# Projection moved to the head of each slot on PE and ACT, with a new PSUM bank rotation for the projection tiles and an earlier first transpose of the block-inverse seed

A Trainium2 kernel in raw Bass, reviewed for correctness before it was run.

## The reference

~~~python
import numpy as np
import jax
import jax.numpy as jnp
def _softmax(x, axis=-1):
    return jax.nn.softmax(x, axis=axis)
def _gelu(x):
    return jax.nn.gelu(x, approximate=True)
def _silu(x):
    return jax.nn.silu(x)
def _sigmoid(x):
    return jax.nn.sigmoid(x)
def _layernorm(x, axis=-1, eps=1e-05):
    m = jnp.mean(x, axis=axis, keepdims=True)
    v = jnp.var(x, axis=axis, keepdims=True)
    return (x - m) / jnp.sqrt(v + eps)
def _scatter_add(tgt, idx, src, axis=0):
    return tgt.at[idx].add(src)
def _segment_sum(src, seg, n):
    return jax.ops.segment_sum(src, seg, n)
kernel_name = 'mk_seq_postln_d1_jaxref_r8_36180f'
def setup_inputs(seed: int=0):
    np.random.seed(seed)
    _w = jnp.asarray
    def _L0_attn_setup():
        import jax, jax.numpy as jnp
        import numpy as np
        B, T, D = (2, 256, 128)
        HEAD_DIM, N_HEADS, N_HH, HEAD_V_DIM, CONV_SIZE = (128, 8, 3, 128, 4)
        def _short_conv(x, w):
            cs = w.shape[-1]
            t = x.shape[1]
            xp = jnp.pad(x, ((0, 0), (cs - 1, 0), (0, 0)))
            y = sum((xp[:, i:i + t, :] * w[:, i] for i in range(cs)))
            return jax.nn.silu(y)
        def _l2norm(x, eps=1e-06):
            return x * jax.lax.rsqrt(jnp.sum(x * x, -1, keepdims=True) + eps)
        def _forward(x, Wq, Wk, Wv, Wb, Wa, A_log, dt_bias, conv_q, conv_k, conv_v, Wg, rms_weight, Wo):
            b, t, _ = x.shape
            h, d, dv, nh = (N_HEADS, HEAD_DIM, HEAD_V_DIM, N_HH)
            q = _short_conv(x @ Wq, conv_q).reshape(b, t, h, d)
            k = _short_conv(x @ Wk, conv_k).reshape(b, t, nh, h, d).transpose(0, 1, 3, 2, 4)
            v = _short_conv(x @ Wv, conv_v).reshape(b, t, nh, h, dv).transpose(0, 1, 3, 2, 4)
            beta = 2.0 * jax.nn.sigmoid(x @ Wb).reshape(b, t, nh, h).transpose(0, 1, 3, 2)
            g = -jnp.exp(A_log) * jax.nn.softplus(x @ Wa + dt_bias)
            q = _l2norm(q) * d ** (-0.5)
            k = _l2norm(k)
            def step(S, inp):
                qt, kt, vt, bt, gt = inp
                S = S * jnp.exp(gt)[..., None, None]
                for i in range(nh):
                    ki, vi, bi = (kt[:, :, i], vt[:, :, i], bt[:, :, i])
                    kS = jnp.einsum('bhd,bhde->bhe', ki, S)
                    S = S + bi[..., None, None] * (ki[..., None] * (vi - kS)[:, :, None, :])
                o = jnp.einsum('bhd,bhde->bhe', qt, S)
                return (S, o)
            xs = tuple((jnp.moveaxis(a, 1, 0) for a in (q, k, v, beta, g)))
            S0 = jnp.zeros((b, h, d, dv), x.dtype)
            _, o = jax.lax.scan(step, S0, xs)
            o = jnp.moveaxis(o, 0, 1)
            gate = (x @ Wg).reshape(b, t, h, dv)
            o = o * jax.lax.rsqrt(jnp.mean(o * o, -1, keepdims=True) + 1e-05) * rms_weight
            o = o * jax.nn.silu(gate)
            return o.reshape(b, t, h * dv) @ Wo
        key = jax.random.key(seed)
        ks = jax.random.split(key, 16)
        h, d, dv, nh, cs = (N_HEADS, HEAD_DIM, HEAD_V_DIM, N_HH, CONV_SIZE)
        f = lambda k, shape, s=0.02: jax.random.normal(k, shape, jnp.float32) * s
        return {'x': f(ks[0], (B, T, D), 1.0), 'cos': f(ks[1], (T, d), 1.0), 'sin': f(ks[2], (T, d), 1.0), 'Wq': f(ks[3], (D, h * d)), 'Wk': f(ks[4], (D, h * d * nh)), 'Wv': f(ks[5], (D, h * dv * nh)), 'Wb': f(ks[6], (D, h * nh)), 'Wa': f(ks[7], (D, h)), 'A_log': jnp.log(jax.random.uniform(ks[8], (h,), jnp.float32, 0.5, 8.0)), 'dt_bias': f(ks[9], (h,), 0.1), 'conv_q': f(ks[10], (h * d, cs), 0.5), 'conv_k': f(ks[11], (h * d * nh, cs), 0.5), 'conv_v': f(ks[12], (h * dv * nh, cs), 0.5), 'Wg': f(ks[13], (D, h * dv)), 'rms_weight': jnp.ones((dv,), jnp.float32), 'Wo': f(ks[14], (h * dv, D))}
    _L0_attn_in = _L0_attn_setup()
    def _L0_ffn_setup():
        import jax, jax.numpy as jnp
        import numpy as np
        import math
        MAX_NORM = 0.95
        CURVATURE = 1.0
        TOP_K = 2
        EPS = 1e-07
        def _project_to_ball(x):
            norm = jnp.clip(jnp.linalg.norm(x, axis=-1, keepdims=True), EPS, None)
            scale = jnp.where(norm > MAX_NORM, MAX_NORM / norm, jnp.ones_like(norm))
            return x * scale
        key = jax.random.key(seed)
        ks = jax.random.split(key, 8)
        B, N, D, E, F = (2, 256, 128, 8, 512)
        x = jax.random.normal(ks[0], (B, N, D), dtype=jnp.float32)
        c = jax.random.normal(ks[1], (E, D), dtype=jnp.float32)
        centroids = c / jnp.linalg.norm(c, axis=-1, keepdims=True) * 0.5
        Wp = jax.random.normal(ks[2], (D, D), dtype=jnp.float32) * 0.02
        bp = jnp.zeros((D,), dtype=jnp.float32)
        W1 = jax.random.normal(ks[3], (E, D, F), dtype=jnp.float32) * 0.02
        b1 = jnp.zeros((E, F), dtype=jnp.float32)
        W2 = jax.random.normal(ks[4], (E, F, D), dtype=jnp.float32) * 0.02
        b2 = jnp.zeros((E, D), dtype=jnp.float32)
        return {'x': x, 'centroids': centroids, 'Wp': Wp, 'bp': bp, 'W1': W1, 'b1': b1, 'W2': W2, 'b2': b2}
    _L0_ffn_in = _L0_ffn_setup()
    _d = {'L0_attn_x': _L0_attn_in['x'], 'L0_attn_cos': _L0_attn_in['cos'], 'L0_attn_sin': _L0_attn_in['sin'], 'L0_attn_Wq': _L0_attn_in['Wq'], 'L0_attn_Wk': _L0_attn_in['Wk'], 'L0_attn_Wv': _L0_attn_in['Wv'], 'L0_attn_Wb': _L0_attn_in['Wb'], 'L0_attn_Wa': _L0_attn_in['Wa'], 'L0_attn_A_log': _L0_attn_in['A_log'], 'L0_attn_dt_bias': _L0_attn_in['dt_bias'], 'L0_attn_conv_q': _L0_attn_in['conv_q'], 'L0_attn_conv_k': _L0_attn_in['conv_k'], 'L0_attn_conv_v': _L0_attn_in['conv_v'], 'L0_attn_Wg': _L0_attn_in['Wg'], 'L0_attn_rms_weight': _L0_attn_in['rms_weight'], 'L0_attn_Wo': _L0_attn_in['Wo'], 'L0_ffn_centroids': _L0_ffn_in['centroids'], 'L0_ffn_Wp': _L0_ffn_in['Wp'], 'L0_ffn_bp': _L0_ffn_in['bp'], 'L0_ffn_W1': _L0_ffn_in['W1'], 'L0_ffn_b1': _L0_ffn_in['b1'], 'L0_ffn_W2': _L0_ffn_in['W2'], 'L0_ffn_b2': _L0_ffn_in['b2']}
    _x0 = _d['L0_attn_x']
    _d['L0_attn_x'] = jax.random.normal(jax.random.fold_in(jax.random.key(seed), 1), (8, 1024, 128), dtype=_x0.dtype)
    del _x0
    return _d
def reference(L0_attn_x, L0_attn_cos, L0_attn_sin, L0_attn_Wq, L0_attn_Wk, L0_attn_Wv, L0_attn_Wb, L0_attn_Wa, L0_attn_A_log, L0_attn_dt_bias, L0_attn_conv_q, L0_attn_conv_k, L0_attn_conv_v, L0_attn_Wg, L0_attn_rms_weight, L0_attn_Wo, L0_ffn_centroids, L0_ffn_Wp, L0_ffn_bp, L0_ffn_W1, L0_ffn_b1, L0_ffn_W2, L0_ffn_b2):
    def _L0_attn_ref(x, cos, sin, Wq, Wk, Wv, Wb, Wa, A_log, dt_bias, conv_q, conv_k, conv_v, Wg, rms_weight, Wo):
        import jax, jax.numpy as jnp
        import numpy as np
        B, T, D = (2, 256, 128)
        HEAD_DIM, N_HEADS, N_HH, HEAD_V_DIM, CONV_SIZE = (128, 8, 3, 128, 4)
        def _short_conv(x, w):
            cs = w.shape[-1]
            t = x.shape[1]
            xp = jnp.pad(x, ((0, 0), (cs - 1, 0), (0, 0)))
            y = sum((xp[:, i:i + t, :] * w[:, i] for i in range(cs)))
            return jax.nn.silu(y)
        def _l2norm(x, eps=1e-06):
            return x * jax.lax.rsqrt(jnp.sum(x * x, -1, keepdims=True) + eps)
        def _forward(x, Wq, Wk, Wv, Wb, Wa, A_log, dt_bias, conv_q, conv_k, conv_v, Wg, rms_weight, Wo):
            b, t, _ = x.shape
            h, d, dv, nh = (N_HEADS, HEAD_DIM, HEAD_V_DIM, N_HH)
            q = _short_conv(x @ Wq, conv_q).reshape(b, t, h, d)
            k = _short_conv(x @ Wk, conv_k).reshape(b, t, nh, h, d).transpose(0, 1, 3, 2, 4)
            v = _short_conv(x @ Wv, conv_v).reshape(b, t, nh, h, dv).transpose(0, 1, 3, 2, 4)
            beta = 2.0 * jax.nn.sigmoid(x @ Wb).reshape(b, t, nh, h).transpose(0, 1, 3, 2)
            g = -jnp.exp(A_log) * jax.nn.softplus(x @ Wa + dt_bias)
            q = _l2norm(q) * d ** (-0.5)
            k = _l2norm(k)
            def step(S, inp):
                qt, kt, vt, bt, gt = inp
                S = S * jnp.exp(gt)[..., None, None]
                for i in range(nh):
                    ki, vi, bi = (kt[:, :, i], vt[:, :, i], bt[:, :, i])
                    kS = jnp.einsum('bhd,bhde->bhe', ki, S)
                    S = S + bi[..., None, None] * (ki[..., None] * (vi - kS)[:, :, None, :])
                o = jnp.einsum('bhd,bhde->bhe', qt, S)
                return (S, o)
            xs = tuple((jnp.moveaxis(a, 1, 0) for a in (q, k, v, beta, g)))
            S0 = jnp.zeros((b, h, d, dv), x.dtype)
            _, o = jax.lax.scan(step, S0, xs)
            o = jnp.moveaxis(o, 0, 1)
            gate = (x @ Wg).reshape(b, t, h, dv)
            o = o * jax.lax.rsqrt(jnp.mean(o * o, -1, keepdims=True) + 1e-05) * rms_weight
            o = o * jax.nn.silu(gate)
            return o.reshape(b, t, h * dv) @ Wo
        return _forward(x, Wq, Wk, Wv, Wb, Wa, A_log, dt_bias, conv_q, conv_k, conv_v, Wg, rms_weight, Wo)
    def _L0_ffn_ref(x, centroids, Wp, bp, W1, b1, W2, b2):
        import jax, jax.numpy as jnp
        import numpy as np
        import math
        MAX_NORM = 0.95
        CURVATURE = 1.0
        TOP_K = 2
        EPS = 1e-07
        def _project_to_ball(x):
            norm = jnp.clip(jnp.linalg.norm(x, axis=-1, keepdims=True), EPS, None)
            scale = jnp.where(norm > MAX_NORM, MAX_NORM / norm, jnp.ones_like(norm))
            return x * scale
        B, N, D = x.shape
        E = centroids.shape[0]
        x_hyper = _project_to_ball(x @ Wp + bp)
        c_proj = _project_to_ball(centroids)
        x_norm_sq = jnp.sum(x_hyper * x_hyper, axis=-1)
        c_norm_sq = jnp.sum(c_proj * c_proj, axis=-1)
        x_norm_sq = jnp.clip(x_norm_sq, None, 0.99)
        c_norm_sq = jnp.clip(c_norm_sq, None, 0.99)
        dot = jnp.einsum('bnd,ed->bne', x_hyper, c_proj)
        diff_sq = jnp.maximum(x_norm_sq[..., None] + c_norm_sq - 2.0 * dot, 0.0)
        denom = (1.0 - x_norm_sq)[..., None] * (1.0 - c_norm_sq) + EPS
        arg = jnp.clip(1.0 + 2.0 * diff_sq / denom, 1.0 + EPS, None)
        dist = jnp.arccosh(arg)
        routing_logits = -dist / math.sqrt(CURVATURE)
        top_v, top_i = jax.lax.top_k(routing_logits, TOP_K)
        top_w = jax.nn.softmax(top_v, axis=-1)
        comb = jnp.sum(jax.nn.one_hot(top_i, E, dtype=x.dtype) * top_w[..., None], axis=2)
        h = jax.nn.gelu(jnp.einsum('bnd,edf->bnef', x, W1) + b1, approximate=False)
        y = jnp.einsum('bnef,efd->bned', h, W2) + b2
        out = jnp.einsum('bne,bned->bnd', comb, y)
        return out
    x = L0_attn_x
    x = _layernorm(x + _L0_attn_ref(x, L0_attn_cos, L0_attn_sin, L0_attn_Wq, L0_attn_Wk, L0_attn_Wv, L0_attn_Wb, L0_attn_Wa, L0_attn_A_log, L0_attn_dt_bias, L0_attn_conv_q, L0_attn_conv_k, L0_attn_conv_v, L0_attn_Wg, L0_attn_rms_weight, L0_attn_Wo), axis=-1)
    x = _layernorm(x + _L0_ffn_ref(x, L0_ffn_centroids, L0_ffn_Wp, L0_ffn_bp, L0_ffn_W1, L0_ffn_b1, L0_ffn_W2, L0_ffn_b2), axis=-1)
    return x
_drawn_inputs = setup_inputs
def setup_inputs(seed=0):
    import zlib
    import numpy as np
    out = dict(_drawn_inputs(seed))
    spreads = {'L0_attn_rms_weight': (1.0, 0.6),
     'L0_ffn_bp': (0.0, 0.1),
     'L0_ffn_b1': (0.0, 0.45),
     'L0_ffn_b2': (0.0, 0.1)}
    factors = {'L0_attn_Wb': 8.0, 'L0_attn_Wa': 43.089, 'L0_attn_A_log': 4.306, 'L0_attn_dt_bias': 141.49}
    for name, (base, spread) in spreads.items():
        noise = np.random.default_rng([zlib.crc32(name.encode()), seed]).standard_normal(out[name].shape)
        drawn = base * np.exp(spread * noise) if base else spread * noise
        out[name] = jnp.asarray(drawn.astype(out[name].dtype))
    for name, factor in factors.items():
        out[name] = (out[name] * factor).astype(out[name].dtype)
    return out
~~~

## The kernel before

This version passed the check below.

Parts that the change does not touch are left out, as marked.

~~~python
from contextlib import ExitStack
import concourse.bass as bass
from concourse import mybir
ALU = mybir.AluOpType
ACT = mybir.ActivationFunctionType
AX = mybir.AxisListType
F32 = mybir.dt.float32
P = 128
NB, NT = 8, 1024
NHEAD = 8
NHH = 3
TAPS = 4
HALO = TAPS - 1
CT = 32
R = CT * NHH
NSC = NB * NT // P
CPS = P // CT
NCH = NSC * CPS
TILES = NHEAD * (1 + 2 * NHH)
BK = CT
NBK = R // BK
SLOTS = 14
assert SLOTS * CPS == TILES
LH = 4
STEPS = 8
INV_AT = {1: 0, 3: 1, 4: 2, 6: 3, 8: 4, 10: 5, 12: 6, 13: 7}
PIECE = min(512, NCH * NHEAD)
NPC = NCH * NHEAD // PIECE
STAGES = ["W0", "H", "H1", "H2", "W1", "H", "H1", "H2"]
assert len(STAGES) == STEPS
EPS_L2 = 1e-6
EPS_RMS = 1e-5
EPS_LN = 1e-5
NE, FF = 8, 512
FC = NE * FF // P
FT = 512
FQ = FT // P
MAX_NORM = 0.95
def need(eng, sem, value):
    if isinstance(value, int) and value <= 0:
        return
    eng.wait_ge(sem, value)
def known(value, low, high):
    return not isinstance(value, int) or low <= value < high
def over(ap, shape, axis):
    return ap.unsqueeze(axis).broadcast_to(shape)
# ... lines 47 to 81 left out
C_ID, C_AFTER, C_UPTO, C_EARLY, C_FIRST = 0, P, 2 * P, 3 * P, 4 * P
C_MERGE = C_FIRST + BK
C_UNIT = C_MERGE + 2 * BK
C_PERM = C_UNIT + BK
C_SIGN = C_PERM + P
C_KEEP = C_SIGN + 1
C_LOWER = C_KEEP + NSC
C_ALL = C_LOWER + NE * NE
def attention_part(nc, x, Wq, Wk, Wv, Wb, Wa, A_log, dt_bias, conv_q, conv_k, conv_v, Wg, rms_weight, Wo,
                   consts, x1):
    ctx = ExitStack()
    with ctx:
        def sb(name, shape):
            return ctx.enter_context(nc.sbuf_tensor(name, shape, F32))
        def pb(name, shape):
            return ctx.enter_context(nc.psum_tensor(name, shape, F32))
        def sem(name):
            return ctx.enter_context(nc.semaphore(name))
# ... lines 100 to 102 left out
        C = sb("C", [P, C_ALL])
# ... lines 104 to 112 left out
        WQ = sb("WQ", [P, NHEAD, P])
        WK = sb("WK", [P, NHH * NHEAD, P])
        WV = sb("WV", [P, NHH * NHEAD, P])
        WG = sb("WG", [P, NHEAD * P])
        WO = sb("WO", [P, NHEAD, P])
        CWQ = sb("CWQ", [P, NHEAD, TAPS])
        CWK = sb("CWK", [P, NHH * NHEAD, TAPS])
        CWV = sb("CWV", [P, NHH * NHEAD, TAPS])
# ... lines 121 to 124 left out
        BETA = sb("BETA", [P, NCH, NHEAD])
        TAIL = sb("TAIL", [P, NCH, NHEAD])
        HEADD = sb("HEADD", [P, NCH, NHEAD])
        WHOLE = sb("WHOLE", [P, NCH, NHEAD])
        G = TAIL
        pctx = ExitStack()
        with pctx:
            def psb(name, shape):
                return pctx.enter_context(nc.sbuf_tensor(name, shape, F32))
            XL = psb("XL", [P, 2, 4, P])
            XLT = psb("XLT", [P, 2, 4 * P])
            RAW = psb("RAW", [P, 2, 16, CT])
            WALL = psb("WALL", [P, 4, CT])
            AEXP = psb("AEXP", [P, NHEAD])
            DTB = psb("DTB", [P, NHEAD])
            Y = psb("Y", [P, NCH, NHEAD])
            U_ = psb("U_", [P, NCH, NHEAD])
            Z = psb("Z", [P, NCH, NHEAD])
            Z2 = psb("Z2", [P, NCH, NHEAD])
            PXT = pctx.enter_context(nc.psum_tensor("PXT", [P, 2, 512], F32))
            PRW = pctx.enter_context(nc.psum_tensor("PRW", [P, 2, 512], F32))
            PTB = pctx.enter_context(nc.psum_tensor("PTB", [P, 2, 512], F32))
# ... lines 147 to 151 left out
            NLOAD = NB * NT // 512
            flat = lambda t: t[:, :, :].rearrange("p a b -> p (a b)")
            NW = 19
            with nc.Block() as block:
# ... lines 156 to 214 left out
                def _(act):
                    act.wait_ge(w_in, 16 * NW)
                    act.activation(AEXP[:, :], AEXP[:, :], ACT.Exp).then_inc(ta, 1)
                    with act.Fori(0, NLOAD // 2) as t:
                        for b in range(2):
                            n = 2 * t + b
                            act.wait_ge(xlt_ps, n + 1)
                            act.activation(XLT[:, b], PXT[:, b], ACT.Copy).then_inc(xlt_sb, 1)
                            act.wait_ge(raw_sb, n + 1)
                            act.activation(BETA[:, bass.ds(n * 16, 16), :], RAW[:, b, :, 0:NHEAD], ACT.Tanh, scale=0.5).then_inc(bt_sb, 1)
                    act.wait_ge(tv, 1)
                    act.activation(flat(U_), flat(U_), ACT.Exp, scale=-1.0).then_inc(ta, 1)
                    for k in range(3 * NPC):
                        to = (HEADD, TAIL, WHOLE)[k % 3]
# ... lines 229 to 231 left out
                    for k in range(3 * NPC, 4 * NPC):
                        act.wait_ge(tab_ps, k + 1)
                        act.activation(flat(BETA)[:, PIECE * (k - 3 * NPC):PIECE * (k - 3 * NPC) + PIECE], PTB[:, k % 2, 0:PIECE], ACT.Copy).then_inc(tab_sb, 1)
                @block.vector
                def _(dve):
# ... lines 237 to 281 left out
        XR = sb("XR", [P, 2, P])
        XRES = sb("XRES", [P, 2, P])
        XT = sb("XT", [P, 2, HALO + P])
        KQ = sb("KQ", [P, 2, NHEAD, CPS, P])
        VT = sb("VT", [P, 2, NHEAD, CPS, R])
        RING = 7
        CY = sb("CY", [P, RING, P])
        SSR = sb("SSR", [P, CPS, NHEAD])
        SSE = sb("SSE", [P, NHEAD])
        QSE = sb("QSE", [P, CPS, 2])
        RT = sb("RT", [P, NHEAD])
        R2 = sb("R2", [P, NHEAD])
        S1 = sb("S1", [P, NHEAD])
        KDS = sb("KDS", [P, NHEAD])
        GM = sb("GM", [P, CPS, NHEAD, CT])
        EX = sb("EX", [R, CPS, NHEAD, CT])
        E2 = sb("E2", [R, NHEAD, CT])
        EM = sb("EM", [P, NHEAD, P])
        U = sb("U", [R, 2, NHEAD, R])
        UQ = sb("UQ", [P, CPS, NHEAD, CT])
        KD = sb("KD", [R, CPS, NHEAD, P])
        VP = sb("VP", [P, 2, NHEAD, P])
# ... lines 304 to 306 left out
        XB = sb("XB", [R, NHEAD, BK])
        X3 = sb("X3", [R, NHEAD, 2 * BK])
        WB = sb("WB", [R, NHEAD, BK])
        T0 = sb("T0", [R, NHEAD, BK])
        T1 = sb("T1", [R, NHEAD, BK])
        GA = sb("GA", [R, NHEAD, 2 * BK])
        YF = sb("YF", [R, NHEAD, R])
        BZ = sb("BZ", [P, NHEAD, P])
        S = sb("S", [P, NHEAD, P])
        GSIL = sb("GSIL", [P, CPS, 2, P])
        OSB = sb("OSB", [P, CPS, 2, P])
        SSO = sb("SSO", [P, NHEAD])
        FA = sb("FA", [P, NHEAD])
        FB = sb("FB", [P, NHEAD])
        OG = sb("OG", [P, CPS, 2, P])
        OGT = sb("OGT", [P, NHEAD, P])
        YL = sb("YL", [P, P])
        ST = sb("ST", [P, 6])
        MV = sb("MV", [P, 2])
        RS = sb("RS", [P, 1])
        X1 = sb("X1", [P, 2, P])
        spare = sb("spare", [P, 1])
        PP = pb("PP", [P, 3, 512])
        PI = pb("PI", [P, 512])
        PB = pb("PB", [P, 512])
        PA = pb("PA", [P, LH, P])
        PK = pb("PK", [P, NHEAD, P])
        inv = PI[0:R, 0:NHEAD * BK].rearrange("p (h c) -> p h c", h=NHEAD)
        join = PB[0:R, :].rearrange("p (h c) -> p h c", h=NHEAD)
        quad = PB[:, :].rearrange("p (h c) -> p h c", h=4)
        ptile = lambda m: PP[:, m % 3, 0:HALO + P]
        row_bank = lambda l, h: (PA, PK)[l][0:R, h % LH]
        lanes = [slice(0, 4), slice(4, 8)]
        heads = [range(0, 4), range(4, 8)]
        ready, begun = sem("ready"), sem("begun")
        qse_sb = sem("qse_sb")
        xr_in, xres_in, x1_out = sems("xr_in"), sems("xres_in"), sems("x1_out")
        xt_ps, xt_sb, proj_ps, tap0_sb, taps_sb, kqv_sb = (sem(n) for n in (
            "xt_ps", "xt_sb", "proj_ps", "tap0_sb", "taps_sb", "kqv_sb"))
        gm_sb, d_ps, e_sb, kr_ps, ssr_sb, sse_sb, r2_sb, rt_sb, s1_sb, kds_sb, e2_sb, em_sb, kd_sb, kk_ps, u_sb = (
            sem(n) for n in ("gm_sb", "d_ps", "e_sb", "kr_ps", "ssr_sb", "sse_sb", "r2_sb", "rt_sb", "s1_sb", "kds_sb",
                             "e2_sb", "em_sb", "kd_sb", "kk_ps", "u_sb"))
        vr_ps, vp_sb, seed_sb, y1_sb, x1t_sb, x2t_sb, x3t_sb, inv_ps, inv_sb, diag_sb, join_ps, join_sb = (
# ... lines 350 to 356 left out
        READY = 9 + CPS * NHEAD
# ... lines 358 to 368 left out
        def lagged(i, half, m):
            return (i - 1, 1 - half, m + TILES) if m < 0 else (i, half, m)
        def taps_of(m):
            kind, hh, h = tile_of(m)
            return {"q": CWQ[:, h], "k": CWK[:, hh * NHEAD + h], "v": CWV[:, hh * NHEAD + h]}[kind]
# ... lines 374 to 377 left out
        def when(i, c):
            n = 4 * i + c
            ahead, prep, invn, run = n, n - 4, n - 5, n - 6
            return ahead, prep, invn, run, *(known(w, 0, NCH) for w in (ahead, prep, invn, run))
        with nc.Block() as block:
            @block.sync
            def _(sp):
                def rows(i):
                    return xf[bass.ds(i * P, P)] if not isinstance(i, int) else xf[i * P:(i + 1) * P]
                def out_rows(i):
                    return x1[bass.ds(i * P, P)] if not isinstance(i, int) else x1[i * P:(i + 1) * P]
                def program(i, half, c):
                    if c == 0 and known(i + 1, 1, NSC):
                        need(sp, xt_ps, i)
                        sp.dma_start(XR[:, 1 - half], rows((i + 1) % NSC)).then_inc(xr_in[1 - half], 16)
                    if c == 1 and known(i - 2, 0, NSC):
                        need(sp, y_sb, i - 2)
                        sp.dma_start(XRES[:, half], rows(i - 2)).then_inc(xres_in[half], 16)
                    if c == 3 and known(i - 2, 0, NSC):
                        sp.wait_ge(x1_sb, i - 1)
                        sp.dma_start(out_rows(i - 2), X1[:, half]).then_inc(x1_out[half], 16)
                sp.dma_start(XR[:, 0], rows(0)).then_inc(xr_in[0], 16)
                all_steps(sp, program)
                for b in range(2):
                    sp.wait_ge(x1_out[b], 16 * (NSC // 2))
            @block.tensor
            def _(pe):
                def transpose_x(i, half):
                    pe.wait_ge(xr_in[half], 16 * ((i + 2 - half) // 2) if isinstance(i, int) else 8 * (i + 2 - half))
                    pe.transpose(PB[:, 0:P], XR[:, half], ident).then_inc(xt_ps, 1)
                def project(i, half, m):
                    kind, hh, h = tile_of(m)
                    T = TILES * i + m
                    if m == 0:
                        pe.wait_ge(xt_sb, 2 * i + 2)
                    need(pe, taps_sb, 3 * (T - 1) if m < 2 else 3 * (T - 2))
                    w = {"q": WQ[:, h], "k": WK[:, hh * NHEAD + h], "v": WV[:, hh * NHEAD + h]}[kind]
                    pe.matmul(ptile(m), w, XT[:, half], start=True, stop=True).then_inc(proj_ps, 1)
                def invert(w, par, k):
                    if k == 0:
                        pe.wait_ge(x1t_sb, w + 1)
                    elif k == 4:
                        pe.wait_ge(x2t_sb, w + 1)
                    else:
                        pe.wait_ge(inv_sb, STEPS * w + k)
                    pe.sem_inc(begun, 1)
                    base, term, _ = stage_bufs(k)
                    for h in range(NHEAD):
                        for b in range(NBK):
                            r = slice(BK * b, BK * b + BK)
                            if STAGES[k][0] == "W":
                                mm = pe.matmul(inv[r, h], U[r, par, h, r], XB[r, h], start=True, stop=True)
                            else:
                                mm = pe.matmul(inv[r, h], WB[r, h], term[r, h], start=True, stop=True)
                    mm.then_inc(inv_ps, 1)
                def old_state(l, run, rs, rc):
                    need(pe, s_sb, 2 * run - 1 + l)
                    if l == 0:
                        if isinstance(run, int):
                            need(pe, o_sb, run)
                        need(pe, vp_sb, min(2 * run + 3, 2 * NCH) if isinstance(run, int) else 2 * run + 3)
                    else:
                        pe.wait_ge(b_sb, 2 * run + 1)
                    for h in heads[l]:
                        mm = pe.matmul(PA[:, h % LH], KQ[:, rs, h, rc], S[:, h], start=True, stop=True)
                    mm.then_inc(ks_ps, 1)
                def rows_k(l, i, c, sc, prep, run):
                    pe.wait_ge(kqv_sb, TILES * i - (LH if l == 0 and c == 0 else 0))
                    if l == 0 and c == 0:
                        pe.wait_ge(e_sb, 2 * i)
# ... lines 448 to 454 left out
                def gram(l, c, sc, prep):
# ... lines 456 to 459 left out
                    mm.then_inc(kk_ps, 1)
                def solve(l, run, prep, do_prep):
                    pe.wait_ge(join_sb, 3 * run + 3)
                    pe.wait_ge(b_sb, 2 * run + 2)
# ... lines 464 to 470 left out
                def read_out(run, rc):
# ... lines 472 to 475 left out
                    mm.then_inc(o_ps, 1)
                def new_state(l, run, rc, prep, do_prep):
                    if do_prep:
                        pe.wait_ge(u_sb, 2 * prep + l + 1)
# ... lines 480 to 483 left out
                def rows_v(l, c, sc, prep, run, do_run):
                    if l == 0:
                        if do_run:
                            pe.wait_ge(o_sb, run + 1)
                        need(pe, vp_sb, 2 * prep - 1)
                    else:
                        pe.wait_ge(u_sb, 2 * prep + 1)
                        if do_run:
# ... lines 492 to 495 left out
                def side_bank_free(i, c, run, do_run):
                    if c == 3 and known(i - 2, 0, NSC):
                        pe.wait_ge(y_sb, i - 1)
                    if c == 0 and known(i - 2, 0, NSC):
                        pe.wait_ge(gsil_sb, 2 * (i - 1))
                    if c == 0 and known(i, 1, NSC + 1):
                        pe.wait_ge(xt_sb, 2 * i + 2)
                    need(pe, join_sb, min(3 * run, 3 * NCH) if isinstance(run, int) else 3 * run)
                def program(i, half, c):
                    ahead, prep, invn, run, do_ahead, do_prep, do_inv, do_run = when(i, c)
                    sc = 1 - half
                    rc, rs = (c - 2) % 4, (half if c < 2 else 1 - half)
                    par = c % 2
                    out_now = c == 2 and known(i - 2, 0, NSC)
                    gate_now = c == 3 and known(i - 1, 0, NSC)
                    next_x = c == 3 and known(i + 1, 1, NSC)
                    for k in range(SLOTS):
                        if do_inv and k in INV_AT:
                            invert(invn, 1 - par, INV_AT[k])
                        if k == 0 and c == 0 and do_prep:
                            side_bank_free(i, c, run, do_run)
                            pe.wait_ge(gm_sb, prep + CPS)
                            pe.matmul(PB[0:R, :], after, GM[R:P, 0:2], start=True, stop=True).then_inc(d_ps, 1)
                            need(pe, s_sb, 2 * run - 1)
                            need(pe, u_sb, 2 * prep - 1)
                            need(pe, vp_sb, 2 * prep)
                            pe.matmul(PK[0:R, 0:LH], after, GM[R:P, 2:4], start=True, stop=True).then_inc(d_ps, 1)
                        if k in (1, 4) and do_run:
                            old_state(k // 4, run, rs, rc)
                        if k in (1, 3) and do_prep:
                            rows_k(k // 2, i, c, sc, prep, run)
                        if k == 2 and do_run:
                            pe.wait_ge(x3t_sb, run + 1)
                            if do_prep and c == 0:
                                pe.wait_ge(e_sb, 2 * i)
                            else:
                                side_bank_free(i, c, run, do_run)
                            mid, hi = slice(BK, 2 * BK), slice(2 * BK, R)
# ... lines 534 to 560 left out
                        if k in (8, 10) and out_now:
                            l = (k - 8) // 2
                            if l == 0:
                                need(pe, join_sb, 3 * run + 3 if do_run else 0)
                                if not do_run:
                                    side_bank_free(i, c, run, do_run)
                            else:
                                pe.wait_ge(ogt_sb, 2 * (i - 2) + 1)
                            pe.wait_ge(og_sb, 2 * (i - 2) + l + 1)
# ... lines 570 to 572 left out
                        if k in (8, 10) and gate_now:
                            l = (k - 8) // 2
                            if l == 0:
                                if do_run:
                                    pe.wait_ge(join_sb, 3 * run + 3)
                                else:
                                    need(pe, e_sb, 2 * i)
                                if known(i - 2, 0, NSC):
                                    pe.wait_ge(y_sb, i - 1)
                            else:
                                pe.wait_ge(gsil_sb, 2 * (i - 1) + 1)
                            wg = WG[:, :].rearrange("p (g j d) -> p g j d", g=2, j=LH)
                            for cc in range(2):
                                t0 = HALO + CT * (2 * l + cc)
                                for j in range(LH):
                                    mm = pe.matmul(quad[CT * j:CT * j + CT, 2 * cc:2 * cc + 2], XT[:, 1 - half, t0:t0 + CT], wg[:, :, j], start=True, stop=True)
                            mm.then_inc(gate_ps, 1)
                        if k == 12 and out_now:
                            pe.wait_ge(ogt_sb, 2 * (i - 1))
                            for h in range(NHEAD):
                                mm = pe.matmul(PB[:, 0:P], OGT[:, h], WO[:, h], start=(h == 0), stop=(h == NHEAD - 1))
                            mm.then_inc(wo_ps, 1)
                        if k == 12 and next_x:
                            if gate_now:
                                pe.wait_ge(gsil_sb, 2 * i)
                            transpose_x(i + 1, 1 - half)
                        if known(i, 0, NSC):
                            project(i, half, SLOTS * c + k)
                pe.wait_ge(ready, READY)
                transpose_x(0, 0)
                all_steps(pe, program)
            @block.scalar
            def _(act):
                def program(i, half, c):
                    ahead, prep, invn, run, do_ahead, do_prep, do_inv, do_run = when(i, c)
                    rc, par = (c - 2) % 4, c % 2
                    out_now = c == 2 and known(i - 2, 0, NSC)
                    gate_now = c == 3 and known(i - 1, 0, NSC)
                    for k in range(SLOTS):
                        if k == 0 and c == 0 and do_prep:
                            need(act, e2_sb, 2 * prep)
                            flat = lambda t: t.rearrange("p c h t -> p (c h t)")
                            act.wait_ge(d_ps, 2 * i - 1)
                            act.activation(flat(EX[:, 0:2]), PB[0:R, :], ACT.Exp).then_inc(e_sb, 1)
                            act.wait_ge(d_ps, 2 * i)
                            act.activation(flat(EX[:, 2:4]), PK[0:R, 0:LH].rearrange("p h c -> p (h c)"), ACT.Exp).then_inc(e_sb, 1)
                        if k in (1, 3) and do_prep:
                            l = k // 2
                            act.wait_ge(kr_ps, 2 * prep + l + 1)
                            need(act, qse_sb, i - 1)
                            for h in heads[l]:
                                op = act.activation(EM[:, h], PK[:, h], ACT.Square, accum_out=SSR[:, c, h:h + 1])
# ... lines 625 to 632 left out
                        if k == 2 and do_run:
                            act.wait_ge(join_ps, 3 * run + 1)
                            act.activation(GA[BK:2 * BK, :, 0:BK], join[BK:2 * BK, :, 0:BK], ACT.Copy, scale=-1.0)
                            act.activation(GA[2 * BK:R], join[2 * BK:R], ACT.Copy, scale=-1.0).then_inc(join_sb, 1)
                        if k == 4 and do_run:
                            act.wait_ge(join_ps, 3 * run + 2)
                            need(act, z_ps, 2 * run)
                            act.activation(YF[BK:2 * BK, :, 2 * BK:R], join[BK:2 * BK, :, 0:BK], ACT.Copy).then_inc(join_sb, 1)
                        if k in (5, 7) and do_prep:
                            l = k // 7
                            act.wait_ge(kds_sb, 2 * prep + l + 1)
                            need(act, s_ps, 2 * (prep - 4) + l + 1)
                            for h in heads[l]:
                                op = act.activation(KD[:, c, h], PK[0:R, h], ACT.Copy, scale=KDS[0:R, h:h + 1])
                            op.then_inc(kd_sb, 1)
                        if k == 6 and do_run:
                            act.wait_ge(join_ps, 3 * run + 3)
                            act.activation(YF[0:BK, :, BK:R], join[0:BK], ACT.Copy).then_inc(join_sb, 1)
                        if k in (8, 9) and do_run:
                            l = k - 8
                            act.wait_ge(z_ps, 2 * run + l + 1)
                            act.activation(BZ[0:R, lanes[l]], (PA[0:R, :], PK[0:R, 0:LH])[l], ACT.Copy).then_inc(z_sb, 1)
                        if k == 11 and do_run:
                            act.wait_ge(o_ps, run + 1)
                            if rc == 0:
                                need(act, og_sb, 2 * (i - 1))
                            act.activation(OSB[:, rc], PA[:, 0:2], ACT.Copy).then_inc(o_sb, 1)
                        if k in (8, 10) and out_now:
                            q, l = i - 2, (k - 8) // 2
                            act.wait_ge(ogt_ps, 2 * q + l + 1)
                            act.wait_ge(sso_sb, 2 * q + 2)
                            to = OGT[:, :, 2 * CT * l:2 * CT * l + 2 * CT].rearrange("p h (c t) -> p c h t", c=2)
                            act.activation(to, PB[:, :].rearrange("p (c h t) -> p c h t", c=2, h=NHEAD), ACT.Copy).then_inc(ogt_sb, 1)
                        if k in (8, 10) and gate_now:
                            q, l = i - 1, (k - 8) // 2
                            act.wait_ge(gate_ps, 2 * q + l + 1)
                            need(act, og_sb, 2 * q)
                            act.activation(GSIL[:, 2 * l:2 * l + 2], PB[:, :].rearrange("p (c g d) -> p c g d", c=2, g=2), ACT.Silu).then_inc(gsil_sb, 1)
                        if k in (12, 13) and do_prep:
                            l = k - 12
                            act.wait_ge(vr_ps, 2 * prep + l + 1)
                            act.wait_ge(rt_sb, prep + 1)
                            need(act, b_sb, 2 * (prep - 2) + l + 1)
                            for h in heads[l]:
                                op = act.activation(VP[0:R, par, h], row_bank(l, h), ACT.Copy, scale=RT[0:R, h:h + 1])
                            op.then_inc(vp_sb, 1)
                        j, jh, m = lagged(i, half, SLOTS * c + k - 3)
                        if known(j, 0, NSC):
                            T = TILES * j + m
                            kind, hh, h = tile_of(m)
                            act.wait_ge(taps_sb, 3 * (T + 1))
                            if kind != "v":
                                need(act, ks_ps, 2 * CPS * (j - 1))
                            to = {"v": VT[:, jh, h, :, hh:R:NHH], "k": KQ[:, jh, h, :, hh:R:NHH], "q": KQ[:, jh, h, :, R:P]}[kind]
                            act.activation(to, CY[:, m % RING].rearrange("p (c t) -> p c t", c=CPS), ACT.Silu).then_inc(kqv_sb, 1)
                        if known(i, 0, NSC):
                            m = SLOTS * c + k
                            T = TILES * i + m
                            act.wait_ge(proj_ps, T + 1)
                            need(act, kqv_sb, T - RING + 1)
                            act.activation(CY[:, m % RING], ptile(m)[:, 0:P], ACT.Copy, scale=taps_of(m)[:, 0:1]).then_inc(tap0_sb, 1)
                act.wait_ge(ready, READY)
                all_steps(act, program)
            @block.vector
            def _(dve):
                def tap(j, m, s):
                    T = TILES * j + m
                    dve.wait_ge(tap0_sb, T + 1)
                    need(dve, taps_sb, 3 * T + s - 1)
                    dve.scalar_tensor_tensor(CY[:, m % RING], ptile(m)[:, s:s + P], taps_of(m)[:, s:s + 1], CY[:, m % RING],
                                             ALU.mult, ALU.add).then_inc(taps_sb, 1)
                def inv_out(w, k):
                    dve.wait_ge(inv_ps, STEPS * w + k + 1)
                    base, _, to = stage_bufs(k)
                    if STAGES[k][0] == "W":
                        dve.tensor_tensor(WB[:, :, :], inv, over(merge[int(STAGES[k][1])], [R, NHEAD, BK], 1), ALU.mult).then_inc(inv_sb, 1)
                    else:
                        if k == 7:
                            need(dve, diag_sb, NBK * w)
                            need(dve, join_ps, 3 * w - 1)
                        dve.tensor_tensor(to[:, :, :], base[:, :, :], inv, ALU.subtract).then_inc(inv_sb, 1)
                def flip(to, of):
                    return dve.transpose(to[:, :, :].rearrange("p h c -> p (h c)"), of[:, :, :].rearrange("p h c -> p (h c)"))
                def add_state(l, run, part):
                    if part == 0:
                        dve.wait_ge(s_ps, 2 * run + l + 1)
                    for h in heads[l][2 * part:2 * part + 2]:
                        op = dve.scalar_tensor_tensor(S[:, h], S[:, h], WHOLE[:, run, h:h + 1], PK[:, h], ALU.mult, ALU.add)
                    if part == 1:
                        op.then_inc(s_sb, 1)
                def group(i, half, c, k, part):
                    ahead, prep, invn, run, do_ahead, do_prep, do_inv, do_run = when(i, c)
                    rc, par = (c - 2) % 4, c % 2
                    out_now = c == 2 and known(i - 2, 0, NSC)
                    gate_now = c == 3 and known(i - 1, 0, NSC)
                    next_x = c == 3 and known(i + 1, 1, NSC)
# ... lines 729 to 761 left out
                    if k in (6, 8) and out_now:
                        q, l = i - 2, (k - 6) // 2
                        if part == 0:
                            dve.wait_ge(fb_sb, q + 1)
                            dve.wait_ge(gsil_sb, 2 * (q + 1))
                        for h in heads[l][2 * part:2 * part + 2]:
                            op = dve.scalar_tensor_tensor(OG[:, h // 2, h % 2], OSB[:, h // 2, h % 2], FB[:, h:h + 1], GSIL[:, h // 2, h % 2], ALU.mult, ALU.mult)
                        if part == 1:
                            op.then_inc(og_sb, 1)
                    if k in (7, 9) and do_prep:
                        l = k // 9
                        if part == 0:
                            dve.wait_ge(kk_ps, 2 * prep + l + 1)
                            dve.wait_ge(em_sb, 2 * prep + l + 1)
                            dve.tensor_tensor(U[:, par, lanes[l]], PK[0:R, lanes[l], 0:R], EM[0:R, lanes[l], 0:R], ALU.mult)
                        else:
                            dve.tensor_tensor(UQ[0:R, c, lanes[l]], PK[0:R, lanes[l], R:P], EM[0:R, lanes[l], R:P], ALU.mult).then_inc(u_sb, 1)
                    if k == 11 and do_run:
                        add_state(0, run, part)
                    if k == 12 and out_now and part == 0:
                        q = i - 2
                        dve.wait_ge(wo_ps, q + 1)
                        dve.wait_ge(xres_in[half], 8 * (q + 2 - half) if not isinstance(q, int) else 16 * ((q + 2) // 2))
                        dve.tensor_tensor(YL[:, :], PB[:, 0:P], XRES[:, half], ALU.add).then_inc(y_sb, 1)
                        dve.wait_ge(y_sb, q + 1)
                        dve.bn_stats(ST[:, :], YL[:, :]).then_inc(st_sb, 1)
                        dve.wait_ge(st_sb, q + 1)
                        dve.memset(spare[:, :], 0.0)
                        dve.bn_aggr(MV[:, :], ST[:, :]).then_inc(mv_sb, 1)
                        dve.wait_ge(mv_sb, 2 * q + 1)
                        dve.tensor_scalar(MV[:, 1:2], MV[:, 1:2], EPS_LN, None, ALU.add).then_inc(mv_sb, 1)
                    if k == 1 and c == 3 and known(i - 2, 0, NSC) and part == 0:
                        q = i - 2
                        dve.wait_ge(rs_sb, q + 1)
                        need(dve, x1_out[half], 8 * (q - half) if not isinstance(q, int) else 16 * (q // 2))
                        dve.tensor_scalar(X1[:, half], YL[:, :], MV[:, 0:1], RS[:, 0:1], ALU.subtract, ALU.mult).then_inc(x1_sb, 1)
                    if k == 12 and next_x and part == 0:
                        x_in(i + 1, 1 - half)
                    if k == 13 and do_prep and part == 1:
                        dve.wait_ge(y1_sb, prep + 1)
                        flip(XB, Y1).then_inc(x1t_sb, 1)
                def program(i, half, c):
                    ahead, prep, invn, run, do_ahead, do_prep, do_inv, do_run = when(i, c)
                    rc, par = (c - 2) % 4, c % 2
                    out_now = c == 2 and known(i - 2, 0, NSC)
                    gate_now = c == 3 and known(i - 1, 0, NSC)
                    next_x = c == 3 and known(i + 1, 1, NSC)
                    for k in range(SLOTS):
                        if do_inv and k in INV_AT:
                            inv_out(invn, INV_AT[k])
                            if INV_AT[k] == 3:
                                dve.wait_ge(inv_sb, STEPS * invn + 4)
                                flip(XB, Y2).then_inc(x2t_sb, 1)
                            if INV_AT[k] == 7:
# ... lines 816 to 820 left out
                                op.then_inc(x3t_sb, 1)
                        j, jh, m = lagged(i, half, SLOTS * c + k - 1)
                        taps = known(j, 0, NSC)
                        if taps:
                            tap(j, m, 1)
# ... lines 826 to 831 left out
                def x_in(i, half):
                    dve.wait_ge(xt_ps, i + 1)
                    dve.tensor_copy(XT[:, half, HALO:], PB[:, 0:P]).then_inc(xt_sb, 1)
                    dve.tensor_scalar(XT[:, half, 0:HALO], XT[:, 1 - half, P:], C[:, bass.ds(C_KEEP + i % NSC, 1)],
                                      None, ALU.mult).then_inc(xt_sb, 1)
# ... lines 837 to 907 left out
def ffn_part(nc, x1, cent, Wp, bp, W1, b1, W2, b2, consts, out):
    ctx = ExitStack()
    with ctx:
        def sb(name, shape):
            return ctx.enter_context(nc.sbuf_tensor(name, shape, F32))
        def pb(name, shape):
            return ctx.enter_context(nc.psum_tensor(name, shape, F32))
        def sem(name):
            return ctx.enter_context(nc.semaphore(name))
        of = out.rearrange("b t d -> (b t) d")
        NI = NB * NT // FT
        C = sb("Cf", [P, C_ALL])
# ... lines 920 to 925 left out
        WP = sb("WP", [P, P])
        BP = sb("BP", [P, 1])
        CEN = sb("CEN", [NE, P])
        CSQ = sb("CSQ", [NE, P])
        cs = sb("cs", [NE, 4])
        CT_ = sb("CT_", [P, NE])
        CTQ = sb("CTQ", [P, NE])
        CNS = sb("CNS", [P, 2, NE])
# ... lines 934 to 936 left out
        XI = sb("XI", [P, 2, FQ, P])
        XIT = sb("XIT", [P, 2, FT])
        XH = sb("XH", [P, FT])
# ... lines 940 to 942 left out
        CMP = sb("CMP", [P, FQ, NE, NE])
        CM2 = sb("CM2", [P, FQ, NE, NE])
        COMB = sb("COMB", [P, 2, FQ, NE])
        CBT = sb("CBT", [NE, FT])
        ACC = sb("ACC", [P, 2, FQ, P])
        HS = sb("HS", [P, 3, FT])
        ST = sb("STf", [P, FQ, 6])
        MV = sb("MVf", [P, FQ, 2])
        VE = sb("VE", [P, FQ])
        RS = sb("RSf", [P, FQ])
        spare = sb("sparef", [P, 1])
        OUT = sb("OUT", [P, 2, FQ, P])
        PT = pb("PT", [P, 512])
        PR = pb("PR", [P, 512])
        PQ = pb("PQ", [P, FQ, 16])
        PC = pb("PC", [P, 512])
        PH = pb("PH", [P, 2, 512])
        PY = pb("PY", [P, 2, 512])
# ... lines 961 to 966 left out
        NWF = 8
        ROUTE = 31
        PR_READY = 18
        LNS = 9
        with nc.Block() as block:
            @block.sync
            def _(sp):
# ... lines 974 to 983 left out
                def step(t, b, more):
                    u = 2 * t + b
                    if more:
                        sp.wait_ge(xt_ps, u) if not isinstance(u, int) or u > 0 else None
                        sp.wait_ge(acc_sb, (NE + 1) * u - NE) if not isinstance(u, int) or u > 0 else None
                        load(u + 1, 1 - b)
                    sp.wait_ge(o_sb, u + 1)
# ... lines 991 to 1002 left out
            def _(pe):
# ... lines 1004 to 1009 left out
                def h_mm(u, b, f):
                    F = FC * u + f
                    need(pe, h_sb, F - 1)
                    pe.matmul(PH[:, f % 2], W1S[:, f // 4, (f % 4) * P:(f % 4 + 1) * P], XIT[:, b], start=True, stop=True).then_inc(h_ps, 1)
                def y_mm(u, f):
                    F = FC * u + f
# ... lines 1016 to 1078 left out
            def _(act):
                act.wait_ge(w_in, 16 * NWF)
                act.activation(CSQ[:, :], CEN[:, :], ACT.Square, accum_out=cs[:, 0:1]).then_inc(cen, 1)
                def gelu(u, f):
                    F = FC * u + f
# ... lines 1084 to 1260 left out
_INS = ['L0_attn_x', 'L0_attn_Wq', 'L0_attn_Wk', 'L0_attn_Wv', 'L0_attn_Wb', 'L0_attn_Wa', 'L0_attn_A_log',
        'L0_attn_dt_bias', 'L0_attn_conv_q', 'L0_attn_conv_k', 'L0_attn_conv_v', 'L0_attn_Wg', 'L0_attn_rms_weight',
        'L0_attn_Wo', 'L0_ffn_centroids', 'L0_ffn_Wp', 'L0_ffn_bp', 'L0_ffn_W1', 'L0_ffn_b1', 'L0_ffn_W2', 'L0_ffn_b2']
def kernel(**inputs):
# ... lines 1265 to 1269 left out
    for name in _INS:
        a = np.ascontiguousarray(inputs[name])
        arrays[f"in_{name}"] = a
        args.append(nc.dram_tensor(f"in_{name}", a.shape, mybir.dt.from_np(a.dtype), kind="ExternalInput").ap())
    a = attn_consts()
    arrays["in_consts"] = a
    consts = nc.dram_tensor("in_consts", a.shape, F32, kind="ExternalInput").ap()
    x1 = nc.dram_tensor("x1", (NB * NT, P), F32, kind="Internal").ap()
    out = nc.dram_tensor("out_0", (NB, NT, P), F32, kind="ExternalOutput").ap()
# ... lines 1279 to 1283 left out
~~~

## The change

The projection matmul and its first-tap copy move from the end of a slot to its front, so that VectorE's taps get their input earlier and the three projection banks stay busy. Since 56 tiles do not divide by three, a table `PBANK` replaces `m % 3`. It puts the two unavoidable short reuse distances at tiles 19 and 53 instead of at the start of each super-chunk. The transpose of `Y1` into `XB` moves one slot earlier, so that the next chunk's inversion can begin without waiting for it.

~~~diff
--- before.py
+++ after.py
@@ -25,8 +25,12 @@
 STEPS = 8
 INV_AT = {1: 0, 3: 1, 4: 2, 6: 3, 8: 4, 10: 5, 12: 6, 13: 7}
 PIECE = min(512, NCH * NHEAD)
 NPC = NCH * NHEAD // PIECE
+PBANK, CLOSE = [0, 1], (19, 53)
+for _m in range(2, TILES):
+    PBANK.append(PBANK[_m - 2] if _m in CLOSE else 3 - PBANK[_m - 1] - PBANK[_m - 2])
+assert len({PBANK[-2], PBANK[-1], PBANK[0]}) == 3 and PBANK[1] not in (PBANK[-1], PBANK[0])
 STAGES = ["W0", "H", "H1", "H2", "W1", "H", "H1", "H2"]
 assert len(STAGES) == STEPS
 EPS_L2 = 1e-6
 EPS_RMS = 1e-5
@@ -333,9 +337,9 @@
         PK = pb("PK", [P, NHEAD, P])
         inv = PI[0:R, 0:NHEAD * BK].rearrange("p (h c) -> p h c", h=NHEAD)
         join = PB[0:R, :].rearrange("p (h c) -> p h c", h=NHEAD)
         quad = PB[:, :].rearrange("p (h c) -> p h c", h=4)
-        ptile = lambda m: PP[:, m % 3, 0:HALO + P]
+        ptile = lambda m: PP[:, PBANK[m], 0:HALO + P]
         row_bank = lambda l, h: (PA, PK)[l][0:R, h % LH]
         lanes = [slice(0, 4), slice(4, 8)]
         heads = [range(0, 4), range(4, 8)]
         ready, begun = sem("ready"), sem("begun")
@@ -409,9 +413,9 @@
                     kind, hh, h = tile_of(m)
                     T = TILES * i + m
                     if m == 0:
                         pe.wait_ge(xt_sb, 2 * i + 2)
-                    need(pe, taps_sb, 3 * (T - 1) if m < 2 else 3 * (T - 2))
+                    need(pe, taps_sb, 3 * (T - 1) if m in CLOSE else 3 * (T - 2))
                     w = {"q": WQ[:, h], "k": WK[:, hh * NHEAD + h], "v": WV[:, hh * NHEAD + h]}[kind]
                     pe.matmul(ptile(m), w, XT[:, half], start=True, stop=True).then_inc(proj_ps, 1)
                 def invert(w, par, k):
                     if k == 0:
@@ -511,8 +515,10 @@
                     next_x = c == 3 and known(i + 1, 1, NSC)
                     for k in range(SLOTS):
                         if do_inv and k in INV_AT:
                             invert(invn, 1 - par, INV_AT[k])
+                        if known(i, 0, NSC):
+                            project(i, half, SLOTS * c + k)
                         if k == 0 and c == 0 and do_prep:
                             side_bank_free(i, c, run, do_run)
                             pe.wait_ge(gm_sb, prep + CPS)
                             pe.matmul(PB[0:R, :], after, GM[R:P, 0:2], start=True, stop=True).then_inc(d_ps, 1)
@@ -595,10 +601,8 @@
                         if k == 12 and next_x:
                             if gate_now:
                                 pe.wait_ge(gsil_sb, 2 * i)
                             transpose_x(i + 1, 1 - half)
-                        if known(i, 0, NSC):
-                            project(i, half, SLOTS * c + k)
                 pe.wait_ge(ready, READY)
                 transpose_x(0, 0)
                 all_steps(pe, program)
             @block.scalar
@@ -608,8 +612,14 @@
                     rc, par = (c - 2) % 4, c % 2
                     out_now = c == 2 and known(i - 2, 0, NSC)
                     gate_now = c == 3 and known(i - 1, 0, NSC)
                     for k in range(SLOTS):
+                        if known(i, 0, NSC):
+                            m = SLOTS * c + k
+                            T = TILES * i + m
+                            act.wait_ge(proj_ps, T + 1)
+                            need(act, kqv_sb, T - RING + 1)
+                            act.activation(CY[:, m % RING], ptile(m)[:, 0:P], ACT.Copy, scale=taps_of(m)[:, 0:1]).then_inc(tap0_sb, 1)
                         if k == 0 and c == 0 and do_prep:
                             need(act, e2_sb, 2 * prep)
                             flat = lambda t: t.rearrange("p c h t -> p (c h t)")
                             act.wait_ge(d_ps, 2 * i - 1)
@@ -684,14 +694,8 @@
                             if kind != "v":
                                 need(act, ks_ps, 2 * CPS * (j - 1))
                             to = {"v": VT[:, jh, h, :, hh:R:NHH], "k": KQ[:, jh, h, :, hh:R:NHH], "q": KQ[:, jh, h, :, R:P]}[kind]
                             act.activation(to, CY[:, m % RING].rearrange("p (c t) -> p c t", c=CPS), ACT.Silu).then_inc(kqv_sb, 1)
-                        if known(i, 0, NSC):
-                            m = SLOTS * c + k
-                            T = TILES * i + m
-                            act.wait_ge(proj_ps, T + 1)
-                            need(act, kqv_sb, T - RING + 1)
-                            act.activation(CY[:, m % RING], ptile(m)[:, 0:P], ACT.Copy, scale=taps_of(m)[:, 0:1]).then_inc(tap0_sb, 1)
                 act.wait_ge(ready, READY)
                 all_steps(act, program)
             @block.vector
             def _(dve):
@@ -796,9 +800,9 @@
                         need(dve, x1_out[half], 8 * (q - half) if not isinstance(q, int) else 16 * (q // 2))
                         dve.tensor_scalar(X1[:, half], YL[:, :], MV[:, 0:1], RS[:, 0:1], ALU.subtract, ALU.mult).then_inc(x1_sb, 1)
                     if k == 12 and next_x and part == 0:
                         x_in(i + 1, 1 - half)
-                    if k == 13 and do_prep and part == 1:
+                    if k == 12 and do_prep and part == 1:
                         dve.wait_ge(y1_sb, prep + 1)
                         flip(XB, Y1).then_inc(x1t_sb, 1)
                 def program(i, half, c):
                     ahead, prep, invn, run, do_ahead, do_prep, do_inv, do_run = when(i, c)
~~~

## The check

The check is the build for the chip, then a run in the instruction-level simulator with its race detector on. The run must end, and the outputs must be finite and agree with the reference within bounds. The ways it can end:

A. it passes
B. a data race: two accesses to the same memory (SBUF, PSUM or DRAM) that nothing orders, a PSUM bank conflict among them
C. a semaphore race: a wait that different increments can meet, or an increment or clear that is not ordered with a wait and can change what the wait sees
D. deadlock or hang: instructions wait on each other for ever, whether the build finds the cycle, the simulator stops, or the run times out
E. NaN or inf turns up in an output or on the way
F. wrong values: finite, but they differ from the reference by more than the check allows
G. a read of memory that was never written or still holds another tile's data, or an access out of bounds
H. the build refuses the kernel: no space, an operand or instruction that the hardware rules do not allow, or a check of the builder such as low-precision accumulation
I. the chip stops the program with an error

## The review, before the run

**Bank table.** For m = 0..18 `PBANK` equals m % 3. Tile 19 takes PBANK[17] = 2, and the cycle then runs 0, 2, 1 from tile 18. Tiles 51..55 get 0, 2, 0, 1, 2. Both asserts hold: {1, 2, 0} has three members, and PBANK[1] = 1 is in neither 2 nor 0.

Reuse distance is 2 at tiles 19 and 53, 4 at tiles 20 and 54, and otherwise 3, including tiles 0 and 1 across the wrap. The wait `3 * (T - 1) if m in CLOSE else 3 * (T - 2)` covers all taps of the bank's previous tile. ACT's copy is covered too, because each tap waits for `tap0_sb`. Safe.

**CY ring.** `need(act, kqv_sb, T - RING + 1)` asks for the Silu of T-7. With the copy now first in the slot, Silu has been issued through T-4. No self-wait, no overwrite.

**XT and PB.** `transpose_x` stays at slot 12 of c = 3, after the gate matmuls. `x_in` waits for `xt_ps`, so the older readers of that XT half are done. Safe.

**Deadlock.** PE project(T) now precedes the rest of slot T except `invert`, and ACT's copy precedes all the rest of its slot, so same-slot PE/ACT waits still resolve. The new edges need VectorE slot T-2 (T-1 for tiles 19 and 53) not to depend on slot T work of PE or ACT. Nothing visible breaks this. The earlier wait on `y1_sb` is safe if its producer does not first wait for inverse stage 7. That producer is not shown, so some risk remains.

**The inverse bank PI deserves the least trust.** Every stage writes `inv`, a view of the single bank PI, and VectorE reads it in `inv_out`. Stages 1–3 and 5–7 wait on `inv_sb`, which says the previous read is over. Stage 4 waits on `x2t_sb`, whose flip follows a wait for `inv_sb` of stage 3.

Stage 0 waits only here: `if k == 0: pe.wait_ge(x1t_sb, w + 1)`. So `x1t_sb` is also the only protection against overwriting PI before `inv_out(w-1, 7)` has read it.

Before the change that was implied. In VectorE's slot 13, `inv_out(invn, 7)` runs at the head of the slot and the flip came later, in part 1. Now the flip runs in slot 12, part 1, and `inv_out(invn, 7)` still runs at the head of slot 13. The increment of `x1t_sb` precedes the read it used to cover.

Numbers for n = 5 and 6:
- At n = 5, slot 12 (absolute 82), the flip for prep = 1 raises `x1t_sb` to 2.
- At absolute slot 83, `inv_out(0, 7)` reads PI and raises `inv_sb` to 8.
- At n = 6, slot 1, PE runs `invert(1, par, 0)` after `x1t_sb >= 2` and writes PI with `start=True`.

Other edges that might order the two:
- project(84), in slot 0 of n = 6, waits for `taps_sb >= 246`, which is tiles 0..81. The last of those taps is in VectorE slot 82, before slot 83.
- project(85) is issued after the invert.
- `x3t_sb` is waited for only in slot 2.
- The `s_sb` wait `2 * run - 1` comes in slot 1 after the invert, or in slot 0 only when c = 0. It reaches back to `add_state(0)` in slot 11.
- `xt_sb` reaches slot 12.
- `begun` is incremented by PE and orders nothing here.

No visible wait on PE before stage 0 reaches VectorE slot 13. PE's matmuls into PI are therefore unordered with VectorE's read of the same bank. As the Trainium skill's PSUM page says, TensorE writing a bank × quadrant while VectorE accesses it is a collision even at different addresses. An early write would also hand stage 7 the wrong product. A second wait in stage 0, `inv_sb >= STEPS * w`, would close it.

**XB itself is safe.** Its last PE reader is stage 4, and VectorE has waited for `inv_ps` of stages 4 to 6 before the flip.

**Numerics, shapes, space.** Arithmetic, operand shapes and allocations are unchanged.

Chances: A 12%, B 77%, C 2%, D 6%, E 0.5%, F 1.5%, G 0.5%, H 0.4%, I 0.1%.

Forecast: B

## The result

The version failed with a data race.

~~~text
PsumBankConflict: PSUM bank conflict (core 0): PE WRITE(PI) and the earlier DVE READ(PI) both use PSUM bank 3, partitions 0-31, and nothing orders them: the earlier instruction is DVE instruction #372 and engine PE is only synchronized with DVE instructions through #371. Two engines may not access one 2048-byte PSUM bank within the same 32-partition quadrant at the same time, reads included and whether or not their bytes overlap (here partitions 0-95 on DVE and 0-31 on PE): the bank is one single-ported RAM per partition and the hardware does not arbitrate. On trn2 the NEFF runs to completion and NRT reports TRAINIUM_NC_ERROR_TYPE_PSUM_COLLISION (NRT_EXEC_COMPLETED_WITH_ERR, code 1004), a colliding read can return corrupted data and a colliding Activation or DVE write is mostly dropped; measured for every pairing of a PE write, an Activation read or write and a DVE read or write in one block, clean across quadrants and across banks. Order the two with a semaphore wait, or put them on different banks. (neuron-cc's scheduler fences such pairs, in a pass concourse does not run; Tile serializes the accesses to each PSUM bank.)
Prior Instruction I-10839 : DVE TensorTensor wait:S[inv_ps]>=8 out=[dt.float32@Y3_set:[[256, 96], [1, 256]]] in=[dt.float32@Y2_set:[[256, 96], [1, 256]], dt.float32@PI_set:[[512, 96], [1, 256]]] op=AluOpType.subtract  update:S[inv_sb]++1
Current Instruction I-878 :  PE Matmult out=[dt.float32@PI_set:[[512, 32], [1, 32]]] in=[dt.float32@XB_set:[[256, 32], [1, 32]], dt.float32@U_set+768:[[1536, 32], [1, 32]]] start_tensor_calc=True stop_tensor_calc=True tile_size=(32, 32) tile_position=(0, 0) 
~~~

## The repair

A later version passed the same check. Against the failing version:

~~~diff
--- before.py
+++ after.py
@@ -413,18 +413,19 @@
                     kind, hh, h = tile_of(m)
                     T = TILES * i + m
                     if m == 0:
                         pe.wait_ge(xt_sb, 2 * i + 2)
                     need(pe, taps_sb, 3 * (T - 1) if m in CLOSE else 3 * (T - 2))
                     w = {"q": WQ[:, h], "k": WK[:, hh * NHEAD + h], "v": WV[:, hh * NHEAD + h]}[kind]
                     pe.matmul(ptile(m), w, XT[:, half], start=True, stop=True).then_inc(proj_ps, 1)
                 def invert(w, par, k):
                     if k == 0:
+                        need(pe, inv_sb, STEPS * w)
                         pe.wait_ge(x1t_sb, w + 1)
                     elif k == 4:
                         pe.wait_ge(x2t_sb, w + 1)
                     else:
                         pe.wait_ge(inv_sb, STEPS * w + k)
                     pe.sem_inc(begun, 1)
                     base, term, _ = stage_bufs(k)
                     for h in range(NHEAD):
                         for b in range(NBK):
~~~

## Why

**The fault.** The line that causes it is `if k == 12 and do_prep and part == 1:` in VectorE's `group`, which was `k == 13` before. It moves `flip(XB, Y1).then_inc(x1t_sb, 1)` one slot earlier. PE still starts a new inversion with only `if k == 0: pe.wait_ge(x1t_sb, w + 1)`.

`x1t_sb` had two duties. It said that `XB` was ready. It also said, by its place in VectorE's program, that the previous inversion's last read of `inv` was over. `inv` is a view of the single bank `PI`, and every inversion stage writes it. In the old order `inv_out(invn, 7)` ran at the head of slot 13 and the flip followed in part 1 of that slot. Now the flip is in slot 12, before that read.

**How the message comes about.**
- The prior instruction waits for `inv_ps` >= 8. By `STEPS * w + k + 1` that is w = 0, k = 7, the read that makes `Y3`.
- w = 0 is inverted at n = 5, so this read stands in absolute slot 56 + 14 + 13 = 83. The flip for prep = 1 stands in slot 82 and brings `x1t_sb` to 2.
- The current instruction reads `XB` and `U_set+768`. `U` has 2 × 8 × 96 elements per partition, so offset 768 is parity 1, head 0, block 0. It writes partitions 0-31 and columns 0-31 of `PI`. That is the first matmul of stage 0 for w = 1, at n = 6, slot 1, where `1 - par` is 1.
- That stage needs `x1t_sb >= 2`, which slot 82 already gives. Another late edge on PE is `project(84)` in slot 0 of n = 6. It waits for `taps_sb >= 246`, so it also reaches only slot 82.

So PE is synchronized through DVE #371, and the read is #372. Whether #371 is the flip or the third tap of slot 82 is not settled, because their order is in lines left out. Both stand before the read.

**The repair.** One line is added to stage 0: `need(pe, inv_sb, STEPS * w)`. Each `inv_out` raises `inv_sb` once, and there are eight stages per chunk. `STEPS * w` is therefore reached only when stage 7 of chunk w - 1 has been read. For w = 1 the value is 8, and the eighth increment is the one on instruction #372 itself.

This is a cure. It orders PE's write after VectorE's read through the semaphore that the read raises. `pe.wait_ge(x1t_sb, w + 1)` stays, because it still guards the contents of `XB`. For w = 0, `need` returns without a wait.

The new wait closes no cycle with its holder. PE posts stage 7 of chunk w - 1 in slot 13 of trip n = w + 4, and waits in slot 1 of the next trip. VectorE's read in between needs that earlier post, not the later stage.

**What is not at fault.** The repair leaves the flip in slot 12, the `PBANK` table, the `CLOSE` wait and the moved `project` and tap-0 copy as they were, and that version passed. None of them was a second fault that this check could find. Putting the flip back into slot 13 would also restore the old order (not run).

The evidence does not show whether the two accesses overlapped in simulated time, nor whether any output would have changed.

## On a chip

Yes, if the two accesses overlap: the Trainium skill's PSUM page reports that a TensorE write and a VectorE read in one bank and quadrant raise a collision error, with status 1004 and mostly wrong data for the reader. If the write lands before the read, stage 7 subtracts the next chunk's product instead of its own, which follows from the code. Nothing shown says how often the timing on a chip would bring them together.

## The review in hindsight

The review was right, in both the letter and the place. The step that decided it was to ask, for the one bank that every inversion stage shares, what protects each stage's write from the previous read, and to find that stage 0 had a different guard from the others. It then set the flip's new slot against the slot of `inv_out(invn, 7)`: "The increment of `x1t_sb` precedes the read it used to cover."

It also counted the other edges before trusting that finding. The `taps_sb >= 246` wait of `project(84)` reaches slot 82, one slot short of the read, which agrees with the tool's #371 against #372. The wait it proposed, `inv_sb >= STEPS * w`, is the one the repair adds.

Its arithmetic on the bank table and the ring agrees with the code, and the repaired version kept both unchanged and passed. No real flaw was found.

## What to carry to other kernels

When an instruction that raises a semaphore is moved earlier in its engine's program, list everything it is moved past. Any of those earlier instructions may have been covered by the same semaphore without being named in the wait.
For a PSUM bank shared by successive stages, check the first stage of each round on its own: the wait for its input is not by itself a wait for the last reader of the bank. Check that the reuse of the bank waits for the increment on that last read, or for a later one that covers it, for every engine that reads it.
